# A change to a kernel

A Trainium2 kernel in raw Bass. Each change is traced through the code before it is run; then its result is given, and at the end why.

## The reference

~~~python
import numpy as np
import jax
import jax.numpy as jnp
def _softmax(x, axis=-1):
    return jax.nn.softmax(x, axis=axis)
def _gelu(x):
    return jax.nn.gelu(x, approximate=True)
def _silu(x):
    return jax.nn.silu(x)
def _sigmoid(x):
    return jax.nn.sigmoid(x)
def _layernorm(x, axis=-1, eps=1e-5):
    m = jnp.mean(x, axis=axis, keepdims=True)
    v = jnp.var(x, axis=axis, keepdims=True)
    return (x - m) / jnp.sqrt(v + eps)
def _scatter_add(tgt, idx, src, axis=0):
    return tgt.at[idx].add(src)
def _segment_sum(src, seg, n):
    return jax.ops.segment_sum(src, seg, n)
kernel_name = 'mk_adj_preln_d1_adj_256_5315cd'
def setup_inputs(seed: int = 0):
    np.random.seed(seed)
    _w = jnp.asarray
    def _rec_inputs():
        import jax
        import jax.numpy as jnp
        _gk = jax.random.key(seed)
        x = -0.0005207 + 1.001 * jax.random.normal(jax.random.fold_in(_gk, 1), (8192, 256), jnp.float32)
        _a = jax.random.bernoulli(jax.random.fold_in(_gk, 2), 0.00390625, (8192, 8192))
        adj = _a.astype(jnp.int32)
        return x, adj
    x, adj = _rec_inputs()
    def _L0_gnn_setup():
        import jax, jax.numpy as jnp
        import numpy as np
        N, F_IN, F_OUT = (8192, 256, 256)
        ALPHA = 0.2
        NEG = -9000000000000000.0
        key = jax.random.key(seed)
        k1, k2, k3, k4, k5 = jax.random.split(key, 5)
        h = jax.random.normal(k1, (N, F_IN), dtype=jnp.float32)
        adj = jax.random.randint(k2, (N, N), 0, 2, dtype=jnp.int32)
        W_w = jax.random.normal(k3, (F_IN, F_OUT), dtype=jnp.float32) / np.sqrt(F_IN)
        W_b = jax.random.normal(k4, (F_OUT,), dtype=jnp.float32) * 0.01
        a = jax.random.normal(k5, (2 * F_OUT, 1), dtype=jnp.float32) / np.sqrt(2 * F_OUT)
        return {'h': h, 'adj': adj, 'W_w': W_w, 'W_b': W_b, 'a': a}
    _L0_gnn_all = _L0_gnn_setup()
    _L0_gnn_in = {k: v for k, v in _L0_gnn_all.items() if k in ('W_w', 'W_b', 'a', )}
    del _L0_gnn_all
    return {
        "x": x,
        "adj": adj,
        "L0_gnn_W_w": _L0_gnn_in["W_w"],
        "L0_gnn_W_b": _L0_gnn_in["W_b"],
        "L0_gnn_a": _L0_gnn_in["a"],
    }
def reference(x, adj, L0_gnn_W_w, L0_gnn_W_b, L0_gnn_a):
    import jax
    import jax.numpy as jnp
    def _L0_gnn_ref(h, adj, W_w, W_b, a):
        import jax, jax.numpy as jnp
        import numpy as np
        N, F_IN, F_OUT = (8192, 256, 256)
        ALPHA = 0.2
        NEG = -9000000000000000.0
        Wh = h @ W_w + W_b
        a1 = a[:F_OUT, 0]
        a2 = a[F_OUT:, 0]
        e = jax.nn.leaky_relu((Wh @ a1)[:, None] + (Wh @ a2)[None, :], negative_slope=ALPHA)
        attention = jnp.where(adj > 0, e, NEG)
        attention = jax.nn.softmax(attention, axis=1)
        h_prime = attention @ Wh
        return h_prime
    h = jnp.maximum(_layernorm(x, axis=-1), 0.0)
    x = x + _L0_gnn_ref(h, adj, L0_gnn_W_w, L0_gnn_W_b, L0_gnn_a)
    return x
_drawn_inputs = setup_inputs
def setup_inputs(seed=0):
    import zlib
    import numpy as np
    out = dict(_drawn_inputs(seed))
    spreads = {}
    factors = {'L0_gnn_W_b': 6.633}
    for name, (base, spread) in spreads.items():
        noise = np.random.default_rng([zlib.crc32(name.encode()), seed]).standard_normal(out[name].shape)
        drawn = base * np.exp(spread * noise) if base else spread * noise
        out[name] = jnp.asarray(drawn.astype(out[name].dtype))
    for name, factor in factors.items():
        out[name] = (out[name] * factor).astype(out[name].dtype)
    return out
~~~

## The kernel

This version passes the check below. Lines that stand in the diff are not repeated here, as marked.

~~~python
import concourse.bass as bass
from concourse import mybir
from contextlib import ExitStack
F32 = mybir.dt.float32
# ... lines 5 to 10 stand in the diff
RMAX = bass.bass_isa.ReduceOp.max
RADD = bass.bass_isa.ReduceOp.add
P = 128
QP = 32
NQ = P // QP
SLOPE = 0.2
# ... lines 17 to 51 stand in the diff
            return ctx.enter_context(nc.sbuf_tensor(name, shape, dt))
# ... lines 53 to 83 stand in the diff
        mv = small[:, 96:128].rearrange("p (n v) -> p n v", n=XG)
        rstd = small[:, 128:192]
        shift = small[:, 192:256]
        ones = small[:, 256:384]
        mean_hi = small[:, 384:512].bitcast(F16)
# ... lines 89 to 95 stand in the diff
        acc = ctx.enter_context(nc.psum_tensor("acc", [P, M, 512], F32))
        ps_hT = [acc[:, 0, :], acc[:, 1, :]]
        ps_wh = [acc[:, 2, :], acc[:, 3, :]]
        ps_tot = acc[:, 4, :]
        s_par = sem("params_loaded")
        s_x = [sem(f"x_loaded{k}") for k in range(NB // XG)]
        s_nat = [sem(f"adj_loaded{k}") for k in range(NAT)]
        s_qst = sem("q_stored")
        s_q = sem("q_loaded")
        s_xr = [sem(f"x_rows_loaded{k}") for k in range(2)]
        s_out = [sem(f"out_stored{k}") for k in range(2)]
        s_ident = sem("ident_step")
        s_wsq = sem("w_squares_in_partition")
        s_wsq_all = sem("w_squares_summed")
        s_wnorm = sem("w_norm_ready")
        s_var = sem("variance_ready")
        s_std = sem("std_ready")
        s_norm = sem("norm_factors_ready")
        s_ext = sem("extremes_ready")
# ... lines 115 to 121 stand in the diff
        s_chain = sem("vector_chain")
        s_bn = sem("bn_step")
        s_h = sem("h_ready")
        s_ht = sem("h_transposed")
        s_hT = sem("hT_ready")
# ... lines 127 to 141 stand in the diff
            for k in range(KF):
                sp.dma_start(Wx[:, k, 0:F], W_w[k * P:(k + 1) * P, :]).then_inc(s_par, 16)
# ... lines 144 to 159 stand in the diff
                sp.dma_start(out_rows[s, half], xr[:, half]).then_inc(s_out[half], 16)
# ... lines 161 to 196 stand in the diff
            for half in range(2):
                sp.wait_ge(s_out[half], 16 * NS)
        @block.gpsimd
        def _(pool):
            nc.gpsimd.memset(ident[:, :], 0.0).then_inc(s_ident, 1)
            pool.wait_ge(s_ident, 1)
            nc.gpsimd.affine_select(out=ident[:, :], in_=ident[:, :], compare_op=ALU.not_equal, fill=1.0, base=0,
                                    pattern=[[-1, P]], channel_multiplier=1).then_inc(s_ident, 1)
            pool.wait_ge(s_wsq, 1)
            nc.gpsimd.partition_all_reduce(sc[:, 1:2], sc[:, 0:1], P, RADD).then_inc(s_wsq_all, 1)
            def add_wh(b, k, first):
                pool.wait_ge(s_wh, b + 1)
                if first:
                    nc.gpsimd.tensor_copy(wh_sum[:, k, :], wh[:, b, :]).then_inc(s_sum, 1)
                else:
                    pool.wait_ge(s_sum, b - 1)
                    nc.gpsimd.tensor_tensor(wh_sum[:, k, :], wh_sum[:, k, :], wh[:, b, :], ALU.add).then_inc(s_sum, 1)
            for k in range(2):
                add_wh(k, k, True)
            with pool.Fori(1, NB // 2) as pair:
                for k in range(2):
                    add_wh(2 * pair + k, k, False)
            pool.wait_ge(s_ext, 1)
            nc.gpsimd.partition_all_reduce(top[:, :], ext[:, :], P, RMAX).then_inc(s_top, 1)
        @block.scalar
        def _(act):
            act.wait_ge(s_par, 16 * (KF + 3))
            nc.scalar.activation(h, Wx[:, :, 0:F], ACT.Square, accum_out=sc[:, 0:1]).then_inc(s_wsq, 1)
            act.wait_ge(s_wsq_all, 1)
            nc.scalar.activation(sc[:, 2:3], sc[:, 1:2], ACT.Sqrt, scale=float(F)).then_inc(s_wnorm, 1)
            def std(k):
                act.wait_ge(s_var, k + 1)
                v = rstd[:, k * XG:(k + 1) * XG]
                nc.scalar.activation(v, v, ACT.Sqrt).then_inc(s_std, 1)
            std(0)
            act.wait_ge(s_norm, 1)
            def normalise(b, k, first):
                if not first:
                    act.wait_ge(s_ht, b - 1)
                nc.scalar.activation(h[:, k, :], x_in[:, b, :], ACT.Relu, scale=rstd[:, bass.ds(b, 1)],
                                     bias=shift[:, bass.ds(b, 1)]).then_inc(s_h, 1)
            def copy_hT(b, k, first):
                act.wait_ge(s_ht, b + 1)
                if not first:
                    act.wait_ge(s_whp, b - 1)
                nc.scalar.copy(hT[:, k, :], ps_hT[k][:, 0:F]).then_inc(s_hT, 1)
            normalise(0, 0, True)
            normalise(1, 1, True)
            copy_hT(0, 0, True)
            normalise(2, 0, False)
            copy_hT(1, 1, True)
            def pairs(lo, hi):
                with act.Fori(lo, hi) as pair:
                    for k in range(2):
                        normalise(2 * pair + k + 1, (k + 1) % 2, False)
                        copy_hT(2 * pair + k, k, False)
            at_pair = 1
            for k in range(1, NB // XG):
                turn = k * XG // 2
                pairs(at_pair, turn - 2)
                std(k)
                pairs(turn - 2, turn - 1)
                act.wait_ge(s_norm, k + 1)
                at_pair = turn - 1
            pairs(at_pair, NB // 2 - 1)
# ... lines 262 to 321 stand in the diff
            def step(ins):
                steps[0] += 1
                ins.then_inc(s_chain, 1)
                dve.wait_ge(s_chain, steps[0])
            dve.wait_ge(s_par, 16 * (KF + 3))
            dve.wait_ge(s_wsq, 1)
            for k in range(KF):
                for n in range(2):
                    step(nc.vector.tensor_tensor_reduce(out=prod, in0=Wx[:, k, 0:F], in1=a_row[:, n, :],
                                                        scale=1.0, scalar=0.0, op0=ALU.mult, op1=ALU.add,
                                                        accum_out=Wx[:, k, F + n:F + n + 1]))
            for n in range(2):
                step(nc.vector.tensor_tensor_reduce(out=prod, in0=bias[:, 0:F], in1=a_row[:, n, :],
                                                    scale=1.0, scalar=0.0, op0=ALU.mult, op1=ALU.add,
                                                    accum_out=bias[:, F + n:F + n + 1]))
            step(nc.vector.memset(ones, 1.0))
            step(nc.vector.memset(tiny[:, :], TINY))
            step(nc.vector.memset(mean[:, :], 0.0))
            step(nc.vector.tensor_reduce(sc[:, 3:4], bias[:, 0:F], AX.X, ALU.max, apply_absolute_value=True))
            def stats(b, n):
                nc.vector.bn_stats(st[:, n, :], x_in[:, b, :]).then_inc(s_bn, 1)
            def norm(k):
                cols = slice(k * XG, (k + 1) * XG)
                dve.wait_ge(s_bn, (k + 1) * XG)
                for n in range(XG):
                    ins = nc.vector.bn_aggr(mv[:, n, :], st[:, n, :])
                step(ins)
                nc.vector.tensor_scalar(rstd[:, cols], mv[:, :, 1], EPS, None, ALU.add).then_inc(s_var, 1)
                dve.wait_ge(s_std, k + 1)
                step(nc.vector.reciprocal(rstd[:, cols], rstd[:, cols]))
                ins = nc.vector.scalar_tensor_tensor(out=shift[:, cols], in0=mv[:, :, 0], scalar=-1.0, in1=rstd[:, cols],
                                                     op0=ALU.mult, op1=ALU.mult)
                ins.then_inc(s_norm, 1)
                dve.wait_ge(s_norm, k + 1)
            def add_bias(b, k):
                dve.wait_ge(s_whp, b + 1)
                nc.vector.tensor_tensor(wh_s_t[:, b, :], ps_wh[k][:, 0:F2], bias[:, :], ALU.add).then_inc(s_wh, 1)
            dve.wait_ge(s_x[0], 16 * NQ)
            for n in range(XG):
                stats(n, n)
            norm(0)
            for k in range(NB // XG):
                first, half, last = k * XG // 2, (2 * k + 1) * XG // 4, (k + 1) * XG // 2
                more = k + 1 < NB // XG
                if more:
                    dve.wait_ge(s_x[k + 1], 16 * NQ)
                for pair in range(first, half):
                    for n in range(2):
                        add_bias(2 * pair + n, n)
                    if more:
                        for n in range(4 * (pair - first), 4 * (pair - first) + 4):
                            stats((k + 1) * XG + n, n)
                if more:
                    norm(k + 1)
                with dve.Fori(half, last) as pair:
# ... lines 377 to 395 stand in the diff
            step(nc.vector.tensor_scalar(z_j[:, :], z_j[:, :], top[:, 1:2], None, ALU.subtract))
            step(nc.vector.tensor_scalar(t_j[:, :], t_j[:, :], top[:, 1:2], None, ALU.add))
            nc.vector.tensor_scalar(sc[:, 5:6], top[:, 0:1], top[:, 1:2], None, ALU.add).then_inc(s_zt, 1)
            step(nc.vector.memset(s_in, 1.0))
# ... lines 400 to 417 stand in the diff
            nc.vector.tensor_copy(mean[0:1, 0:F], mean_hi[0:1, :])
            nc.vector.tensor_copy(mean[0:1, F:F1], sc[0:1, 8:9])
# ... lines 420 to 438 stand in the diff
                dve.wait_ge(s_xr[half], 16 * s + 16)
                nc.vector.reciprocal(rden[:, lo:lo + H], acc[:, lo:lo + H, F]).then_inc(s_rden, 1)
                dve.wait_ge(s_rden, 2 * s + (half + 1))
# ... lines 442 to 467 stand in the diff
        def _(pe):
            pe.wait_ge(s_ident, 2)
            def transpose_h(b, k, first):
                pe.wait_ge(s_h, b + 1)
                if not first:
                    pe.wait_ge(s_hT, b - 1)
                for c in range(KF):
                    ins = nc.tensor.transpose(ps_hT[k][:, c * P:(c + 1) * P], h[:, k, c * P:(c + 1) * P], ident)
                ins.then_inc(s_ht, 1)
            def project(b, k, first):
                pe.wait_ge(s_hT, b + 1)
                if not first:
                    pe.wait_ge(s_wh, b - 1)
                for c in range(KF):
                    ins = nc.tensor.matmul(ps_wh[k][:, 0:F2], hT[:, k, c * P:(c + 1) * P], Wx[:, c, :],
                                           start=(c == 0), stop=(c == KF - 1))
                ins.then_inc(s_whp, 1)
            transpose_h(0, 0, True)
            transpose_h(1, 1, True)
            project(0, 0, True)
            transpose_h(2, 0, False)
            project(1, 1, True)
            with pe.Fori(1, NB // 2 - 1) as pair:
                for k in range(2):
                    transpose_h(2 * pair + k + 1, (k + 1) % 2, False)
                    project(2 * pair + k, k, False)
            transpose_h(NB - 1, 1, False)
            project(NB - 2, 0, False)
            project(NB - 1, 1, False)
            pe.wait_ge(s_sum, NB)
            for k in range(2):
# ... lines 499 to 539 stand in the diff
_INS = ["x", "adj", "L0_gnn_W_w", "L0_gnn_W_b", "L0_gnn_a"]
def kernel(**inputs):
    import numpy as np
    import concourse.bacc as bacc
    from concourse.bass_utils import run_bass_kernel_spmd
    nc = bacc.Bacc("TRN2", target_bir_lowering=False, num_devices=1)
    arrays, args = {}, []
    for name in _INS:
        arr = np.ascontiguousarray(inputs[name])
        arrays[f"in_{name}"] = arr
        args.append(nc.dram_tensor(f"in_{name}", arr.shape, mybir.dt.from_np(arr.dtype), kind="ExternalInput").ap())
    out = nc.dram_tensor("out", arrays["in_x"].shape, F32, kind="ExternalOutput").ap()
    gat_layer(nc, *args, out)
    r = run_bass_kernel_spmd(nc, [arrays], core_ids=[0])
    return r.results[0]["out"]
~~~

## The check

Each version is built for the chip and then run in the instruction-level simulator with its race detector on. The run must end, and the outputs must be finite and agree with the reference within bounds. A version can fail by a data race, a semaphore race, a deadlock, NaN or inf, wrong values, a read of memory that it has not written, or a refusal by the build. The simulator fills memory that was never written with NaN and refuses most reads of bytes that still belong to an earlier tile.

## Change 1, to the kernel above

~~~diff
--- before.py
+++ after.py
@@ -5,6 +5,7 @@
 F16 = mybir.dt.float16
 BF16 = mybir.dt.bfloat16
 I32 = mybir.dt.int32
+F8 = mybir.dt.float8e5
 ALU = mybir.AluOpType
 ACT = mybir.ActivationFunctionType
 AX = mybir.AxisListType
@@ -17,35 +18,38 @@
 EPS = 1e-5
 EXPONENT = 0x7F800000
 HEADROOM = 2.0 ** 11
-BIG = 2.0 ** 96
+TOP_WEIGHT = 2.0 ** 12
+EDGE = 2.0 ** 14
 TINY = 2.0 ** -100
 def gat_layer(nc, x, adj, W_w, W_b, a, out):
     N, F = x.shape
     F1 = F + 1
     F2 = F + 2
-    JQ = N // NQ
-    NW = JQ // (2 * QP)
-    NB = 2 * NW
+    NB = N // P
     R = 1024
     NS = N // R
     M = R // P
     H = M // 2
-    CW = 4
-    RING = 2 * CW
-    NC = NW // CW
-    SETS = 4
+    NC = 4
+    Y = NB // NC
+    CW = Y // 4
+    NI = Y // 2
+    NK = NB // 2
+    SETS = 8
     SQ = R // QP // SETS
     NSET = NC * SETS
     NAT = 4
+    R8 = 6
+    RING = 4
     KF = F // P
-    XG = 16
+    XG = Y
     AHEAD = 2
-    x_cols = x.rearrange("(a w c e) f -> a c w (e f)", a=NQ, c=QP, e=2)
+    x_cols = x.rearrange("(a k w c e) f -> a k c w (e f)", a=NQ, k=NC, w=CW, c=QP)
     x_rows = x.rearrange("(s h m p) f -> s h p m f", h=2, m=H, p=P)
     out_rows = out.rearrange("(s h m p) f -> s h p m f", h=2, m=H, p=P)
     adj_v = adj.rearrange("(s n q r) (a k j) -> s n k a r q j", n=SETS, q=SQ, r=QP, a=NQ, k=NC)
     q_dram = nc.dram_tensor("q_rows", [NS, R], F32)
-    q_store = q_dram.ap().rearrange("s (p f) -> (s p) f", f=NB)
+    q_store = q_dram.ap().rearrange("s r -> (s r)").rearrange("(a z c e) -> a c z e", a=NQ, z=NC * CW, c=QP)
     ctx = ExitStack()
     with ctx:
         def sb(name, shape, dt):
@@ -53,31 +57,36 @@
         def sem(name):
             return ctx.enter_context(nc.semaphore(name))
         X = sb("X", [P, NB + AHEAD, F2], F32)
+        X16 = X[:, :, :].bitcast(F16).rearrange("p b (k f) -> p b k f", k=2)
         wh_s_t = X[:, AHEAD:AHEAD + NB, :]
         wh = X[:, AHEAD:AHEAD + NB, 0:F]
         wh_one = X[:, AHEAD:AHEAD + NB, 0:F1]
         s_in = X[:, AHEAD:AHEAD + NB, F]
         t_in = X[:, AHEAD:AHEAD + NB, F1]
-        nat = sb("adj_rows", [P, NAT, SQ, CW * 2 * QP], I32)
-        rows16 = sb("adj_rows16", [P, 2, SQ, CW * 2 * QP], BF16)
-        cols16 = sb("adj_cols16", [P, CW, R, 2], BF16)
-        q_bc = sb("q_bc", [P, 2, R], F32)
+        nat = sb("adj_rows", [P, NAT, SQ, 4 * QP * CW], I32)
+        rows8 = sb("adj_rows8", [P, R8, SQ, 4 * QP * CW], F8)
+        cols8 = sb("adj_cols8", [P, CW, R, 4], F8)
         xr = sb("xr", [P, 2, H, F], F32)
         tiny = sb("tiny", [P, P], BF16)
         mean = sb("mean_wh", [P, F2], F16)
         r_j = sb("r_j", [P, NB], F32)
         c_j = sb("c_j", [P, NB], F32)
+        sigma = sb("sigma", [P, 1], F32)
         rden = sb("rden", [P, M], F32)
-        work = sb("work", [P, RING * 2 * R], F32)
-        Wt = work[:, :].rearrange("p (w e i) -> p w e i", w=RING, e=2)
+        EB = 2 * RING - 1
+        work = sb("work", [P, 2 * RING * R + EB * R + R], F32)
+        Wt = work[:, 0:2 * RING * R].rearrange("p (u e i) -> p u e i", u=RING, e=2)
+        Et = work[:, 2 * RING * R:(2 * RING + EB) * R].bitcast(F16).rearrange("p (b k i) -> p b k i", b=EB, k=2)
+        q_odd = sb("q_odd", [P, R], F32)
+        q_bc = [work[:, (2 * RING + EB) * R:], q_odd[:, :]]
         x_in = work[:, :].rearrange("p (b f) -> p b f", b=NB)
         h = xr[:, 0, 0:2, :]
         hT = xr[:, 0, 2:4, :]
         prod = h[:, 0, :]
         a_row = hT
-        Wx = q_bc[:, 1, 0:KF * F2].rearrange("p (k f) -> p k f", k=KF)
-        bias = q_bc[:, 1, KF * F2:(KF + 1) * F2]
-        ident = q_bc[:, 1, (KF + 1) * F2:(KF + 1) * F2 + P]
+        Wx = q_odd[:, 0:KF * F2].rearrange("p (k f) -> p k f", k=KF)
+        bias = q_odd[:, KF * F2:(KF + 1) * F2]
+        ident = q_odd[:, (KF + 1) * F2:(KF + 1) * F2 + P]
         wh_sum = xr[:, 1, 0:2, :]
         small = xr[:, 1, 2:4, :].rearrange("p k f -> p (k f)")
         st = small[:, 0:96].rearrange("p (n v) -> p n v", n=XG)
@@ -89,7 +98,6 @@
         t_j = sb("t_j", [P, NB], F32)
         z_j = sb("z_j", [P, NB], F32)
         q_j = sb("q_j", [P, NB], F32)
-        q_rows = sb("q_rows_sb", [P, NB], F32)
         ext = sb("ext", [P, 2], F32)
         top = sb("top", [P, 2], F32)
         sc = sb("sc", [P, 16], F32)
@@ -115,7 +123,7 @@
         s_top = sem("extremes_of_all_ready")
         s_zt = sem("exponents_ready")
         s_exp = sem("exps_ready")
-        s_qn = sem("q_in_rows")
+        s_qn = sem("q_ready")
         s_c = sem("column_factors_ready")
         s_tot = sem("sum_wh_in_psum")
         s_mean = sem("mean_wh_ready")
@@ -127,15 +135,26 @@
         s_whp = sem("wh_in_psum")
         s_wh = sem("wh_ready")
         s_sum = sem("wh_summed")
+        s_xhi = sem("x_hi_ready")
         s_X = sem("X_ready")
         s_cast = sem("adj_cast")
         s_T = sem("adj_transposed")
         s_W = sem("products_ready")
         s_M = sem("weights_ready")
-        s_pe = sem("word_block_multiplied")
+        s_H = sem("weights_hi_ready")
+        s_E = sem("weights_split")
+        s_pe = sem("units_multiplied")
+        s_pn = sem("f32_block_multiplied")
         s_fin = sem("acc_complete")
         s_rden = sem("rden_ready")
         s_ev = sem("acc_read")
+        LAST = RING - 1
+        def whole(b):
+            return b % (2 * RING) == 2 * RING - 1
+        def splits(b):
+            return b + 1 - (b + 1) // (2 * RING)
+        NPE = NK - 3
+        NPN = NK // RING - 1
         block = ctx.enter_context(nc.Block())
         @block.sync
         def _(sp):
@@ -144,16 +163,15 @@
             sp.dma_start(bias[:, 0:F], W_b.rearrange("(o f) -> o f", o=1).broadcast_to([P, F])).then_inc(s_par, 16)
             for k in range(2):
                 sp.dma_start(a_row[:, k, :], a[k * F:(k + 1) * F, :].rearrange("f o -> o f").broadcast_to([P, F])).then_inc(s_par, 16)
-            for k in range(NB // XG):
-                w = slice(k * XG // 2, (k + 1) * XG // 2)
-                xw = x_in[:, k * XG:(k + 1) * XG, :].rearrange("p (w e) f -> p w (e f)", e=2)
+            for k in range(NC):
+                xk = x_in[:, k * Y:(k + 1) * Y, :].rearrange("p (w e) f -> p w (e f)", e=4)
                 for q in range(NQ):
-                    sp.dma_start(xw[QP * q:QP * (q + 1)], x_cols[q, :, w, :]).then_inc(s_x[k], 16)
+                    sp.dma_start(xk[QP * q:QP * (q + 1)], x_cols[q, k]).then_inc(s_x[k], 16)
             def load_adj(s, n):
-                for q in range(NQ):
-                    sp.dma_start(nat[QP * q:QP * (q + 1), n % NAT], adj_v[s, n % SETS, n // SETS, q]).then_inc(s_nat[n % NAT], 16)
-            def load_q(s, half):
-                sp.dma_start(q_bc[:, half], q_dram.ap()[bass.ds(s, 1), :].broadcast_to([P, R])).then_inc(s_q, 16)
+                for q in range(SQ):
+                    sp.dma_start(nat[:, n % NAT, q], adj_v[s, n % SETS, n // SETS, :, :, q]).then_inc(s_nat[n % NAT], 16)
+            def load_q(s):
+                sp.dma_start(q_bc[s % 2], q_dram.ap()[s:s + 1, :].broadcast_to([P, R])).then_inc(s_q, 16)
             def load_xr(s, half):
                 sp.dma_start(xr[:, half], x_rows[s, half]).then_inc(s_xr[half], 16)
             def store(s, half):
@@ -161,36 +179,31 @@
             for n in range(NAT):
                 load_adj(0, n)
             sp.wait_ge(s_qn, 1)
-            sp.dma_start(q_store, q_rows[:, :]).then_inc(s_qst, 16)
-            sp.wait_ge(s_qst, 16)
-            load_q(0, 0)
-            for n in range(NAT, NSET):
-                sp.wait_ge(s_cast, n - NAT + 1)
-                load_adj(0, n)
-                if n == 12:
-                    sp.wait_ge(s_mean, 1)
-                    load_q(1, 1)
-                    for half in range(2):
-                        load_xr(0, half)
-            def super_row(s, odd, last):
+            for q in range(NQ):
+                sp.dma_start(q_store[q], q_j[QP * q:QP * (q + 1), :].rearrange("p (z e) -> p z e", e=4)).then_inc(s_qst, 16)
+            sp.wait_ge(s_qst, 16 * NQ)
+            load_q(0)
+            for s in range(NS):
                 for n in range(NSET):
-                    sp.wait_ge(s_cast, NSET * s + (n - NAT + 1))
+                    if s == 0 and n < NAT:
+                        continue
+                    sp.wait_ge(s_cast, NSET * s + n - NAT + 1)
                     load_adj(s, n)
-                    if n == 8 and not last:
-                        sp.wait_ge(s_W, NW * s)
-                        load_q(s + 1, 1 - odd)
-                    if n == 12:
+                    if n == 8 and s + 1 < NS:
+                        if s == 0:
+                            sp.wait_ge(s_mean, 1)
+                        else:
+                            sp.wait_ge(s_W, NK * s)
+                        load_q(s + 1)
+                    if n == 12 and s:
                         for half in range(2):
                             sp.wait_ge(s_ev, M * s - H * (1 - half))
                             store(s - 1, half)
                     if n == 20:
                         for half in range(2):
-                            sp.wait_ge(s_out[half], 16 * s)
+                            if s:
+                                sp.wait_ge(s_out[half], 16 * s)
                             load_xr(s, half)
-            with sp.Fori(0, NS // 2 - 1) as two:
-                super_row(2 * two + 1, 1, False)
-                super_row(2 * two + 2, 0, False)
-            super_row(NS - 1, 1, True)
             for half in range(2):
                 sp.wait_ge(s_ev, M * NS - H * (1 - half))
                 store(NS - 1, half)
@@ -262,60 +275,93 @@
             normalise(NB - 1, 1, False)
             copy_hT(NB - 2, 0, False)
             copy_hT(NB - 1, 1, False)
-            def cast(s, c, m, first=False):
-                n = SETS * c + m
-                act.wait_ge(s_nat[m], 16 * NQ * NC * s + 16 * NQ * (c + 1))
-                if not first:
-                    act.wait_ge(s_T, NSET * s + (n - 1))
-                nc.scalar.activation(rows16[:, m % 2], nat[:, m], ACT.Relu, scale=BIG).then_inc(s_cast, 1)
-            def product(s, odd, c, i, first=False):
-                k = CW * c + i
+            def cast(g, m):
+                n = SETS * g + m
+                act.wait_ge(s_nat[n % NAT], 16 * SQ * (n // NAT + 1))
+                if n >= R8:
+                    act.wait_ge(s_T, n - R8 + 1)
+                nc.scalar.activation(rows8[:, n % R8], nat[:, n % NAT], ACT.Relu, scale=EDGE, saturate=False).then_inc(s_cast, 1)
+            def product(g, i):
+                s, k = g // NC, NI * (g % NC) + i
                 if k == 0:
                     act.wait_ge(s_q, 16 * s + 16)
-                if not first:
-                    if k == RING - 1:
-                        act.wait_ge(s_fin, M * s)
+                before = NK * s + k - RING
+                if before >= 0:
+                    act.wait_ge(s_E, before + 1)
+                    if i % RING == LAST:
+                        if before % NK == NK - 1:
+                            act.wait_ge(s_fin, M * s)
+                        else:
+                            act.wait_ge(s_pn, NPN * s + k // RING)
+                for e in range(2):
+                    ins = nc.scalar.mul(Wt[:, i % RING, e, :], q_bc[s % 2], r_j[:, 2 * k + e:2 * k + e + 1])
+                ins.then_inc(s_W, 1)
+            def high(g, i):
+                s, k = g // NC, NI * (g % NC) + i
+                act.wait_ge(s_M, NK * s + k + 1)
+                before = NK * s + k - RING
+                if before >= 0:
+                    row, u = before // NK, before % NK
+                    if u >= NK - 2:
+                        act.wait_ge(s_fin, M * row + M)
                     else:
-                        act.wait_ge(s_pe, (NW - 1) * s + (k - RING + 1 + (1 if k < RING else 0)))
-                for e in range(2):
-                    ins = nc.scalar.mul(Wt[:, k % RING, e, :], q_bc[:, odd, :], r_j[:, 2 * k + e:2 * k + e + 1])
-                ins.then_inc(s_W, 1)
-            def chunk(s, odd, c, first=False, last=False):
-                end = last and c == NC - 1
-                nx = (s, odd, c + 1) if c + 1 < NC else (s + 1, 1 - odd, 0)
-                n2 = (s, c + 2) if c + 2 < NC else (s + 1, c + 2 - NC)
-                early = first and c == 0
-                if not end:
-                    product(*nx, 0, early)
-                    product(*nx, 1, early)
-                    cast(nx[0], nx[2], 1)
-                    cast(nx[0], nx[2], 2)
-                    product(*nx, 2, early)
-                    product(*nx, 3, early)
-                    cast(nx[0], nx[2], 3)
-                if not (last and c + 2 >= NC):
-                    cast(*n2, 0)
-            for m in range(2):
-                cast(0, 0, m, True)
+                        act.wait_ge(s_pe, NPE * row + max(u, 1))
+                at, n = 2 * (i % RING), 1 if i % RING == LAST else 2
+                nc.scalar.copy(Et[:, at:at + n, 0, :], Wt[:, i % RING, 0:n, :]).then_inc(s_H, 1)
+            def x_high(k):
+                for b in (2 * k, 2 * k + 1):
+                    if not whole(b):
+                        if b >= AHEAD:
+                            act.wait_ge(s_X, b - AHEAD + 1)
+                        nc.scalar.mul(X16[:, b, 0, 0:F1], wh_one[:, b, :], c_j[:, b:b + 1]).then_inc(s_xhi, 1)
+            for m in range(4):
+                cast(0, m)
             act.wait_ge(s_zt, 1)
             nc.scalar.activation(q_j[:, :], z_j[:, :], ACT.Exp, scale=1.0 - SLOPE)
             nc.scalar.activation(r_j[:, :], t_j[:, :], ACT.Exp, scale=1.0 - SLOPE)
             nc.scalar.activation(c_j[:, :], t_j[:, :], ACT.Exp, scale=SLOPE)
-            nc.scalar.activation(sc[:, 6:7], sc[:, 5:6], ACT.Exp, scale=SLOPE).then_inc(s_exp, 1)
-            for m in range(2, SETS):
-                cast(0, 0, m)
-            cast(0, 1, 0)
+            nc.scalar.activation(sc[:, 6:7], sc[:, 5:6], ACT.Exp, scale=SLOPE)
+            nc.scalar.activation(sc[:, 9:10], sc[:, 5:6], ACT.Exp, scale=1.0 - SLOPE).then_inc(s_exp, 1)
+            for m in range(4, SETS):
+                cast(0, m)
             act.wait_ge(s_exp, 1)
-            for i in range(CW):
-                product(0, 0, 0, i, True)
-            for c in range(NC):
-                chunk(0, 0, c, first=True)
-            with act.Fori(0, NS // 2 - 1) as two:
-                for odd in (1, 0):
-                    for c in range(NC):
-                        chunk(2 * two + (2 - odd), odd, c)
-            for c in range(NC):
-                chunk(NS - 1, 1, c, last=True)
+            act.wait_ge(s_c, 1)
+            act.wait_ge(s_sum, NB)
+            for i in range(3):
+                product(0, i)
+            cast(1, 0)
+            def unit_high(g, i):
+                if g < NC:
+                    x_high(NI * g + i)
+                high(g, i)
+            def ahead(make, g, i):
+                if g < NC * NS:
+                    make(g, i)
+            for g in range(NC * NS):
+                unit_high(g, 0)
+                unit_high(g, 1)
+                ahead(cast, g + 1, 1)
+                ahead(cast, g + 1, 2)
+                product(g, 3)
+                unit_high(g, 2)
+                product(g, 4)
+                unit_high(g, 3)
+                ahead(cast, g + 1, 3)
+                product(g, 5)
+                product(g, 6)
+                ahead(cast, g + 1, 4)
+                unit_high(g, 4)
+                unit_high(g, 5)
+                ahead(cast, g + 1, 5)
+                product(g, 7)
+                ahead(product, g + 1, 0)
+                unit_high(g, 6)
+                unit_high(g, 7)
+                ahead(cast, g + 1, 6)
+                ahead(cast, g + 1, 7)
+                ahead(product, g + 1, 1)
+                ahead(product, g + 1, 2)
+                ahead(cast, g + 2, 0)
         @block.vector
         def _(dve):
             steps = [0]
@@ -377,19 +423,20 @@
                     for n in range(2):
                         add_bias(2 * pair + n, n)
             dve.wait_ge(s_wh, NB)
-            def transpose(s, c, m, first=False):
-                dve.wait_ge(s_cast, NSET * s + (SETS * c + m + 1))
-                if not first:
-                    dve.wait_ge(s_M, NW * s + CW * c)
-                rows = cols16[:, :, m * SQ * QP:(m + 1) * SQ * QP, :].rearrange("p w i e -> p w (i e)").bitcast(I32)
+            def transpose(g, m):
+                n = SETS * g + m
+                dve.wait_ge(s_cast, n + 1)
+                if g:
+                    dve.wait_ge(s_M, NI * g)
+                rows = cols8[:, :, m * SQ * QP:(m + 1) * SQ * QP, :].rearrange("p w i e -> p w (i e)").bitcast(I32)
                 nc.vector.transpose(rows.rearrange("p w (q r) -> p q w r", q=SQ),
-                                    rows16[:, m % 2].bitcast(I32).rearrange("p q (w c) -> p q w c", w=CW)).then_inc(s_T, 1)
+                                    rows8[:, n % R8].bitcast(I32).rearrange("p q (w c) -> p q w c", w=CW)).then_inc(s_T, 1)
             step(nc.vector.tensor_copy(t_j[:, :], t_in))
             nc.vector.tensor_reduce(ext[:, 0:1], t_j[:, :], AX.X, ALU.max)
             step(nc.vector.tensor_reduce(sc[:, 4:5], t_j[:, :], AX.X, ALU.min))
             nc.vector.tensor_scalar(ext[:, 1:2], sc[:, 4:5], -1.0, None, ALU.mult).then_inc(s_ext, 1)
-            for m in range(2):
-                transpose(0, 0, m, True)
+            for m in range(4):
+                transpose(0, m)
             dve.wait_ge(s_top, 1)
             step(nc.vector.tensor_scalar(sc[:, 10:11], top[:, 0:1], -1.0, None, ALU.mult))
             step(nc.vector.tensor_scalar(z_j[:, :], s_in, sc[:, 10:11], top[:, 1:2], ALU.max, ALU.min))
@@ -400,18 +447,17 @@
             dve.wait_ge(s_wnorm, 1)
             step(nc.vector.tensor_scalar(sc[:, 3:4], sc[:, 3:4], sc[:, 2:3], 1.0, ALU.add, ALU.max))
             dve.wait_ge(s_exp, 1)
-            by_w = q_j[:, :].rearrange("p (w e) -> p e w", e=2)
-            by_c = q_rows[:, :].rearrange("p (c e) -> p e c", e=2)
-            nc.vector.transpose(by_c[:, 0], by_w[:, 0])
-            nc.vector.transpose(by_c[:, 1], by_w[:, 1]).then_inc(s_qn, 1)
+            def inverse_power(o, v, top_value):
+                step(nc.vector.tensor_scalar(o.bitcast(I32), v.bitcast(I32), EXPONENT, EXPONENT, ALU.bitwise_and, ALU.bitwise_xor))
+                step(nc.vector.tensor_scalar(o, o, top_value, None, ALU.mult))
+            inverse_power(sigma[:, :], sc[:, 9:10], TOP_WEIGHT)
+            nc.vector.tensor_scalar(q_j[:, :], q_j[:, :], sigma[:, :], None, ALU.mult).then_inc(s_qn, 1)
             step(nc.vector.tensor_scalar(sc[:, 7:8], sc[:, 6:7], sc[:, 3:4], None, ALU.mult))
-            step(nc.vector.tensor_scalar(sc[:, 8:9].bitcast(I32), sc[:, 7:8].bitcast(I32), EXPONENT, EXPONENT,
-                                         ALU.bitwise_and, ALU.bitwise_xor))
-            step(nc.vector.tensor_scalar(sc[:, 8:9], sc[:, 8:9], HEADROOM, None, ALU.mult))
+            inverse_power(sc[:, 8:9], sc[:, 7:8], HEADROOM)
             nc.vector.tensor_scalar(c_j[:, :], c_j[:, :], sc[:, 8:9], 2.0, ALU.mult, ALU.mult).then_inc(s_c, 1)
             dve.wait_ge(s_c, 1)
-            for m in range(2, SETS):
-                transpose(0, 0, m, True)
+            for m in range(4, SETS):
+                transpose(0, m)
             dve.wait_ge(s_tot, 1)
             step(nc.vector.tensor_scalar(sc[:, 11:12], sc[:, 8:9], 1.0 / N, None, ALU.mult))
             step(nc.vector.tensor_scalar(mean_hi, ps_tot[:, 0:F], sc[:, 11:12], None, ALU.mult))
@@ -420,19 +466,27 @@
             nc.vector.scalar_tensor_tensor(out=mean[QP:QP + 1, 0:F], in0=ps_tot[QP:QP + 1, 0:F], scalar=sc[QP:QP + 1, 11:12],
                                            in1=mean_hi[QP:QP + 1, :], op0=ALU.mult, op1=ALU.subtract).then_inc(s_mean, 1)
             dve.wait_ge(s_sum, NB)
-            def weights(s, c, i):
-                k = CW * c + i
-                dve.wait_ge(s_W, NW * s + (k + 1))
-                dve.wait_ge(s_T, NSET * s + SETS * (c + 1))
-                edges = cols16[:, i].rearrange("p i e -> p e i")
-                slot = Wt[:, k % RING]
-                nc.vector.scalar_tensor_tensor(out=slot, in0=slot, scalar=1.0, in1=edges,
+            def weights(g, i):
+                dve.wait_ge(s_W, NI * g + i + 1)
+                dve.wait_ge(s_T, SETS * (g + 1))
+                edges = cols8[:, i // 2, :, 2 * (i % 2):2 * (i % 2) + 2].rearrange("p i e -> p e i")
+                slot = Wt[:, i % RING]
+                nc.vector.scalar_tensor_tensor(out=slot, in0=slot, scalar=sigma[:, 0:1], in1=edges,
                                                op0=ALU.max, op1=ALU.min).then_inc(s_M, 1)
-            def x_scaled(k):
+            def low(g, i):
+                dve.wait_ge(s_H, NI * g + i + 1)
+                at, n = 2 * (i % RING), 1 if i % RING == LAST else 2
+                nc.vector.tensor_tensor(Et[:, at:at + n, 1, :], Wt[:, i % RING, 0:n, :], Et[:, at:at + n, 0, :],
+                                        ALU.subtract).then_inc(s_E, 1)
+            def x_low(k):
                 for b in (2 * k, 2 * k + 1):
-                    if b >= AHEAD:
+                    if whole(b):
                         dve.wait_ge(s_X, b - AHEAD + 1)
-                    nc.vector.tensor_scalar(X[:, b, 0:F1], wh_one[:, b, :], c_j[:, b:b + 1], None, ALU.mult).then_inc(s_X, 1)
+                        nc.vector.tensor_scalar(X[:, b, 0:F1], wh_one[:, b, :], c_j[:, b:b + 1], None, ALU.mult).then_inc(s_X, 1)
+                    else:
+                        dve.wait_ge(s_xhi, splits(b))
+                        nc.vector.scalar_tensor_tensor(out=X16[:, b, 1, 0:F1], in0=wh_one[:, b, :], scalar=c_j[:, b:b + 1],
+                                                       in1=X16[:, b, 0, 0:F1], op0=ALU.mult, op1=ALU.subtract).then_inc(s_X, 1)
             def finish(s, half):
                 lo = H * half
                 dve.wait_ge(s_fin, M * s + (lo + H))
@@ -442,26 +496,39 @@
                 for m in range(lo, lo + H):
                     nc.vector.scalar_tensor_tensor(out=xr[:, half, m - lo, :], in0=acc[:, m, 0:F], scalar=rden[:, m:m + 1],
                                                    in1=xr[:, half, m - lo, :], op0=ALU.mult, op1=ALU.add).then_inc(s_ev, 1)
-            def chunk(s, c, first=False, last=False):
-                end = last and c == NC - 1
-                nx = (s, c + 1) if c + 1 < NC else (s + 1, 0)
-                for i in range(CW):
-                    if first:
-                        x_scaled(CW * c + i)
-                    if i == 2 and c == 1 and not first:
-                        for half in range(2):
-                            finish(s - 1, half)
-                    weights(s, c, i)
-                for m in range(SETS):
-                    if not end:
-                        transpose(*nx, m)
-            for c in range(NC):
-                chunk(0, c, first=True)
-            with dve.Fori(1, NS - 1) as s:
-                for c in range(NC):
-                    chunk(s, c)
-            for c in range(NC):
-                chunk(NS - 1, c, last=True)
+            def unit_low(g, i):
+                if g < NC:
+                    x_low(NI * g + i)
+                low(g, i)
+            def turn(g, lo, hi):
+                if g + 1 < NC * NS:
+                    for m in range(lo, hi):
+                        transpose(g + 1, m)
+            def finish_last(g, half):
+                if g and g % NC == 0:
+                    finish(g // NC - 1, half)
+            for g in range(NC * NS):
+                weights(g, 0)
+                weights(g, 1)
+                unit_low(g, 0)
+                unit_low(g, 1)
+                finish_last(g, 0)
+                weights(g, 2)
+                weights(g, 3)
+                finish_last(g, 1)
+                unit_low(g, 2)
+                weights(g, 4)
+                unit_low(g, 3)
+                weights(g, 5)
+                weights(g, 6)
+                unit_low(g, 4)
+                unit_low(g, 5)
+                weights(g, 7)
+                turn(g, 0, 4)
+                unit_low(g, 6)
+                turn(g, 4, 6)
+                unit_low(g, 7)
+                turn(g, 6, 8)
             for half in range(2):
                 finish(NS - 1, half)
         @block.tensor
@@ -499,41 +566,58 @@
                 ins = nc.tensor.matmul(ps_tot[:, 0:F], ones, wh_sum[:, k, :], start=(k == 0), stop=(k == 1))
             ins.then_inc(s_tot, 1)
             pe.wait_ge(s_mean, 1)
-            def part(m, k, e, last=False):
-                return nc.tensor.matmul(acc[:, m, 0:F1], Wt[:, k % RING, e, m * P:(m + 1) * P], X[:, 2 * k + e, 0:F1],
-                                        start=False, stop=last)
-            def first_blocks(s, first):
-                pe.wait_ge(s_M, NW * s + 1)
+            def part(m, k, e, n, last=False):
+                return nc.tensor.matmul(acc[:, m, 0:F1], Et[:, 2 * (k % RING) + e, 1 if n == 2 else 0, m * P:(m + 1) * P],
+                                        X16[:, 2 * k + e, 1 if n == 1 else 0, 0:F1], start=False, stop=last)
+            def in_f32(m, k):
+                return nc.tensor.matmul(acc[:, m, 0:F1], Wt[:, LAST, 1, m * P:(m + 1) * P], X[:, 2 * k + 1, 0:F1],
+                                        start=False, stop=False)
+            def first_units(s, first):
+                pe.wait_ge(s_E, NK * s + 2)
                 if first:
-                    pe.wait_ge(s_X, 2)
+                    pe.wait_ge(s_X, 4)
                 for m in range(M):
                     if not first:
                         pe.wait_ge(s_ev, M * s + (m + 1 - M))
                     nc.tensor.matmul(acc[:, m, 0:F1], tiny[:, :], mean[:, 0:F1], start=True, stop=False)
-                    for e in range(2):
-                        ins = part(m, 0, e)
+                    for k in range(2):
+                        for e in range(2):
+                            for n in range(3):
+                                ins = part(m, k, e, n)
                 ins.then_inc(s_pe, 1)
-            def blocks(s, k, first):
-                pe.wait_ge(s_M, NW * s + (k + 1))
+            def unit(s, k, first):
+                if k % RING == LAST:
+                    pe.wait_ge(s_M, NK * s + (k + 1))
+                    if first:
+                        pe.wait_ge(s_X, 2 * k + 2)
+                    for m in range(M):
+                        ins = in_f32(m, k)
+                    ins.then_inc(s_pn, 1)
+                pe.wait_ge(s_E, NK * s + (k + 1))
                 if first:
                     pe.wait_ge(s_X, 2 * k + 2)
-                for e in range(2):
+                for e in range(1 if k % RING == LAST else 2):
                     for m in range(M):
-                        ins = part(m, k, e)
+                        for n in range(3):
+                            ins = part(m, k, e, n)
                 ins.then_inc(s_pe, 1)
-            def last_blocks(s, first):
-                pe.wait_ge(s_M, NW * s + NW)
+            def last_units(s, first):
+                pe.wait_ge(s_E, NK * s + NK)
                 if first:
                     pe.wait_ge(s_X, NB)
                 for m in range(M):
                     for e in range(2):
-                        ins = part(m, NW - 1, e, e == 1)
+                        for n in range(3):
+                            part(m, NK - 2, e, n)
+                    in_f32(m, NK - 1)
+                    for n in range(3):
+                        ins = part(m, NK - 1, 0, n, n == 2)
                     ins.then_inc(s_fin, 1)
             def super_row(s, first):
-                first_blocks(s, first)
-                for k in range(1, NW - 1):
-                    blocks(s, k, first)
-                last_blocks(s, first)
+                first_units(s, first)
+                for k in range(2, NK - 2):
+                    unit(s, k, first)
+                last_units(s, first)
             super_row(0, True)
             with pe.Fori(1, NS) as s:
                 super_row(s, False)
~~~

### Trace

1. Hunks, in order.
 - F8 is float8e5. BIG becomes TOP_WEIGHT and EDGE. Now NB=64, NC=4, Y=16, CW=4, NI=8, NK=32, SETS=8, SQ=4, NSET=32, R8=6, RING=4.
 - New views `x_cols` and `q_store`.
 - New buffers `X16`, `rows8`, `cols8`, `sigma`, `Et`, `q_odd`; `q_bc[0]` moves into the tail of `work`; `q_rows` goes.
 - New semaphores s_xhi, s_H, s_E, s_pn.
 - The sync program is unrolled, with a new `load_adj`.
 - Scalar gains `high` and `x_high`; vector gains `low` and `x_low`; tensor uses three fp16 products per block, plus one fp32 block in every four units.

2. Space in bytes per partition: X 66*258*4=68112; nat 32768; rows8 12288; cols8 16384; xr 8192; tiny 256; mean 516; r_j and c_j 512; sigma 4; rden 32; work (8+7+1)*1024*4=65536; q_odd 4096; t_j, z_j, q_j 768; ext, top, sc 80. The sum is 209544. The Trainium skill's SBUF page leaves about 208 KiB, so about 3,300 remain, and small padding on nineteen tensors fits.

3. Do the index maps agree? Node = a*2048 + k*512 + w*128 + c*4 + e. `x_cols` puts it at partition 32a+c, block 16k+4w+e. In `rows8`, four fp8 values form one I32, and 32x32 blocks swap r with c. `weights` takes `cols8[:, i // 2, :, 2 * (i % 2)...]`, so b = 16k+2i+e, matching `r_j[:, 2 * k + e...]`. `q_store` has z=4k+w, e=4, equal to q_j column 4z+e. All agree.

4. Is the new adjacency DMA well formed? Destination `nat[:, n % NAT, q]` is [128,512]; source `adj_v[..., :, :, q]` is [4,32,512] in (a, r, j) order. Counts and order match, and the SBUF side steps partitions only in dim 0. Whether the builder takes the unlike ranks is not printed; nothing shown refuses it. Four DMAs give 64 per slot, as `16 * SQ * (n // NAT + 1)` expects.

5. Values. `inverse_power` gives 2^(128-e), so sigma*v lies in [2^13, 2^14). v = exp(0.8(tmax-tmin)) bounds q*r, so weights stay below EDGE=2^14, which fp8e5 holds exactly (a power of two under its range). Under `max sigma` then `min edge`, a non-edge gives 0 and an edge its scaled weight. The common factor cancels in the division. fp16 tops out at 65504, so the high half is finite. For X, 2*c_j*sc8*wh stays below 2^14. The dropped lo*lo term is about 2^-22 relative. The count column 1.0 scales alike, and the 2^-100 fallback is negligible. s_in is reset to 1.0 before s_c.

6. X aliasing. Block b overwrites wh block b-2. `x_high` for b=2 waits s_X>=1, for b=9 s_X>=8. `x_low` of block 5 waits `splits(5)`=6, and for b=8 `splits`=8 (block 7 is whole). Writing whole block 7 needs block 5 read by Scalar; that was covered by the s_xhi wait, and s_X>=6. Pool reads of wh end at s_sum=64, awaited on both engines.

7. Ring of Wt. `product` k=4 waits s_E>=1, so Scalar's and Vector's reads are over. In slot 3, e=1 is read by `in_f32`: k=7 waits s_pn>=1, k=31 s_pn>=7; row s, k=3 waits s_fin>=8s. PE posts s_pn at k=3,7,...,27, seven times = NPN. These match.

8. Ring of Et. s_pe gets 1 for units 0 and 1, then one each for 2..29: 29 = NK-3. Reuse at k=4 waits max(0,1)=1; k=6 waits 2; in the next row, k=0 waits 29(s-1)+28 and k=2 waits s_fin>=8s. `low` writes only after s_H, so it inherits this. Slot 3 uses index 6 alone, the last of EB=7. PE waits s_E, which follows s_H.

9. Rows8 and cols8. cast n waits s_T>=n-5, which is the transpose of n-6. `transpose(g,...)` waits s_M>=8g, so the last reader of cols8 is done.

10. Deadlock, group 0. Scalar: high 0, high 1, casts 9 and 10 (T>=4,5; 8 done), product 3, high 2. Vector: weights 0,1, low 0,1, weights 2 (product 2 issued), weights 3 (product 3), low 2, weights 4 (product 4 needs E1). Later high 4 needs s_pe 1, given by E2 and X4. product 7 needs s_pn 1, with M4 and X8 available from low 3. cast 14 needs T>=9: Vector reaches turn 0..3 after weights 7, using casts 8..11. Transposes 12 and 13 need casts issued before high 6. Cast 15 needs T>=10, cast 16 T>=11. The group closes.

11. Deadlock, row change g=4s. high 2 waits s_fin 8s; PE needs s_E 32s, complete in g-1. `finish` needs the xr load issued at n=20 of the row before. high 4 needs s_pe 29s+1, whose s_ev waits follow both finishes, ahead of low 2. SP is held at n=12 until the finishes, while cast n=13 comes after high 5. At n=8 SP waits s_W 32s; that product precedes any cast of n=9. The last group has no casts or turns, through its guards. It drains.

12. s_q. Can load_q(s+1) be in flight with load_q(s)? It is issued after s_cast 32s+5, and cast (4s,4) precedes product(4s,0), so for s=0 and s=1 no printed wait strictly orders load s complete. The DMA page warns about two DMAs sharing one semaphore. The old first row has the same shape: load_q(1) followed s_cast 9, ahead of the first product's s_q wait. From s=1 on, load_q(s) is a whole row older. At s=0, s_mean stands between. This is a residual risk rather than an observed overlap.

13. Reused memory. `q_bc[0]` covers x_in blocks 60..63; load_q(0) follows s_qn, after all projections. q_odd and xr (wh_sum, small) are reloaded only after s_mean, which SP waits for at n=8 before n=20. Nothing unwritten is read: Et indices 0..6 and X16 columns 0:257 are all written first.

14. Operands. fp16 matmuls, 257 columns, one bank each; `tiny`'s start=True opens each bank and the rest accumulate. Lo halves start at byte 516, element aligned. Vector reads two SBUF inputs, both at partition 0. Sigma is fp32 [P,1].

15. Weighing: no certain fault was met. The order of risk is the s_q sharing (step 12), then the builder's view of the DMA ranks and `saturate=False`. The riskiest new access is the fp16 overwrite of X over wh, closed by `act.wait_ge(s_X, b - AHEAD + 1)`. The forecast is a pass.

Verdict before the run: it passes the check (chance of passing: 77 in 100).

### Result

The version failed with a semaphore race.

~~~text
SemaphoreRace: SP (I-122) increments semaphore 110:q_loaded from 16 to 32 and is not ordered after Activation (I-1843)'s wait for it >= 16, which can be met by SP (I-95) (incremented it to 16) and also by this update: on hardware the wait may pass after either.
~~~

## Trying a fix

Step 12 found this: I-95 is `load_q(0)`, I-122 is `load_q(1)`, and I-1843 is the `s_q` wait in `product(0, 0)`. `load_q(2)` shares the gap. Waiting on SP for load `s` supplies the missing order without tying SP to Scalar's progress.

~~~diff
--- before.py
+++ after.py
@@ -195,4 +195,5 @@
                         else:
                             sp.wait_ge(s_W, NK * s)
+                        sp.wait_ge(s_q, 16 * s + 16)
                         load_q(s + 1)
                     if n == 12 and s:
~~~

Each later increment of `s_q` now follows the increments that the earlier wait counts, in all rows. The count `16 * s + 16` is exactly what loads 0 to `s` supply, and those loads are already issued, so SP cannot deadlock on the new wait. No space is added. The remaining risk is a second fault hidden behind this one, in the fp16 rings, the values or the `float8e5` cast. Chance of passing: 83 in 100.

The patched version passed the check.

The run confirms that the patched program meets neither this race nor another fault that the check can see; it was not run on a chip. `sp.wait_ge(s_q, 16 * s + 16)` cures the fault in all rows. It gives up an overlap of `load_q(s)` with `load_q(s + 1)`, and it holds back the SP work behind that wait until `load_q(s)` has landed. One semaphore for each half of `q_bc` would be another way, untested here.

## Why change 1 failed

The rule is that of the race detector. For a wait for at least a count, an increment that the wait did not count is safe when it is ordered after the wait, or after the increments that the wait counted. Before the change the first order held: the cast that SP awaited came after the first product, and so after its s_q wait.

The Trainium skill's DMA page supports harm on a chip: two DMAs in flight on one semaphore can fill the count before the first has landed, giving a stale `q_bc[0]`. It would depend on timing and was not run.

The trace in hindsight. Step 12 reached the place and failed. It saw that no printed wait strictly orders the pair, then excused the gap with "The old first row has the same shape: load_q(1) followed s_cast 9, ahead of the first product's s_q wait". The count of 9 is right, but the order is false. The old Activation program issued 2+2+1 = 5 casts before its first product, so cast 9, for which `if n == 12` waited, came after the s_q wait. That protected it. The change moved the load to n=8, a wait for 5, and raised the casts ahead of the first product to eight.

"At s=0, s_mean stands between" was also unchecked: s_mean depends on nothing after that wait. "A whole row older" says only when `load_q(s)` was issued; it orders neither its completion nor the wait for it before `load_q(s+1)`. The step asked whether two loads could overlap and took age for an answer.

Step 15 then called this a risk, though no printed path orders the pair.

To carry over. When a change moves a DMA that raises a shared semaphore, or reorders the consumer's work, find what the issuer awaits before the next DMA: something that orders it after the consumer's wait on the earlier value, or after the increments that this wait counts, such as the earlier DMA's own full count. Count the increments issued before that wait in both versions.
